# A change to a kernel

A Trainium2 kernel in raw Bass. Each change is traced through the code before it is run; then its result is given, and at the end why.

## The inputs

From the reference program:

~~~python
kernel_name = 'mk_conv_preact_d2_conv_nchw256_4965d5'
~~~

The reference program's inputs, by name, type and shape:

~~~text
x: float32 [8, 256, 56, 56]
L0_conv_dw_off_w: float32 [256, 1, 7, 7]
L0_conv_dw_off_b: float32 [256]
L0_conv_pw_off_w: float32 [18, 256, 1, 1]
L0_conv_pw_off_b: float32 [18]
L0_conv_dw_msk_w: float32 [256, 1, 7, 7]
L0_conv_dw_msk_b: float32 [256]
L0_conv_pw_msk_w: float32 [9, 256, 1, 1]
L0_conv_pw_msk_b: float32 [9]
L0_conv_weight: float32 [256, 256, 3, 3]
L0_conv_bias: float32 [256]
L1_conv_conv_w: float32 [256, 1024]
L1_conv_gamma: float32 [256]
L1_conv_beta: float32 [256]
~~~

## The kernel

This version passes the check below. Parts that the changes do not touch are left out, as marked.

~~~python
from contextlib import ExitStack
import concourse.bass as bass
from concourse import mybir
F32 = mybir.dt.float32
I32 = mybir.dt.int32
U32 = mybir.dt.uint32
ALU = mybir.AluOpType
ACT = mybir.ActivationFunctionType
B, C, H, W = 8, 256, 56, 56
P = 128
CH = C // P
HW = H * W
ROWS = 8
NG = H // ROWS
GP = ROWS * W
TROWS = 2
NT = ROWS // TROWS
TP = TROWS * W
K = 9
NO = 3 * K
KS = 7
PAD = KS // 2
WP = W + 2 * PAD
ZW = ROWS * WP
TS = H + 2
TE = -(-TS * TS // TP) * TP
GATHERS = K * NT
SLOTS = 9
# ... lines 29 to 35 stand in the diff
    tables = [nc.dram_tensor(f"table{i}", (TE, 4, C), F32, kind="Internal").ap() for i in range(2)]
    x1_d = nc.dram_tensor("x1_d", (B, C, HW), F32, kind="Internal").ap()
    y_d = nc.dram_tensor("y_d", (B, C, HW), F32, kind="Internal").ap()
    x_v = x.rearrange("b (m p) h w -> b p m (h w)", p=P)
    x1_v = x1_d.rearrange("b (m p) n -> b p m n", p=P)
    y_v = y_d.rearrange("b (m p) n -> b p m n", p=P)
    out_v = out.rearrange("b (m p) h w -> b p m (h w)", p=P)
    with ExitStack() as ctx:
        def sb(name, shape, dt=F32):
            return ctx.enter_context(nc.sbuf_tensor(name, shape, dt))
        def sem(name):
            return ctx.enter_context(nc.semaphore(name))
        w_def = sb("w_def", [P, CH, K, C])
        w_z = sb("w_z", [P, CH, KS, 2, P])
        w_l1 = sb("w_l1", [P, CH, 5, C])
# ... lines 51 to 65 left out
        pos = sb("pos", [TP, NT, NO])
        clamped = sb("clamped", [TP, NT, 2 * K])
        cell_i = sb("cell_i", [TP, NT, 2 * K], I32)
        cell_r = sb("cell_r", [TP, NT, 2 * K])
        above = sb("above", [TP, NT, 2 * K])
        cell = sb("cell", [TP, NT, 2 * K])
        frac = sb("frac", [TP, NT, 2 * K])
# ... lines 73 to 80 stand in the diff
        slots_all = sb("slots", [P, SLOTS, 4, C])
        slots = slots_all[0:TP]
# ... lines 83 to 93 stand in the diff
        st_y = sb("st_y", [P, CH, B * NG, 6])
        bn = sb("bn", [P, CH, 8])
# ... lines 96 to 109 stand in the diff
        table_written = [sem(f"table_written{i}") for i in range(2)]
        z_ready = sem("z_ready")
        z_copied = sem("z_copied")
# ... lines 113 to 117 left out
        sp_passed, dve_passed, pe_passed = sem("sp_passed"), sem("dve_passed"), sem("pe_passed")
# ... lines 119 to 125 left out
        samp_copied = sem("samp_copied")
        tap_done = sem("tap_done")
        xres_loaded = sem("xres_loaded")
        x1_ready = sem("x1_ready")
        x1_stats = sem("x1_stats")
# ... lines 131 to 137 stand in the diff
        rows_free = sem("rows_free")
        ybuf_free = sem("ybuf_free")
        y_stored = [sem(f"y_stored{i}") for i in range(2)]
# ... lines 141 to 146 left out
        out_stored = [sem(f"out_stored{m}") for m in range(CH)]
# ... lines 148 to 151 left out
        dw_tmp = x1img[:, 0, 0:2 * CH * KS * KS].rearrange("p (f c k) -> p f c k", f=2, c=CH)
        pwb_tmp = x1img[0:TP, 0, 512:512 + NO]
        grid_tmp = x1img[0:TP, 1, 0:NG * NT * NO].rearrange("p (t o) -> p t o", o=NO)
        dwb_wide = x1img[:, 0, 1024:1024 + 2 * CH * TP].rearrange("p (f c n) -> p f c n", f=2, c=CH)
        bias_row = x1img[0:TP, 0, 2048:2048 + NO]
        def gather_no(n):
# ... lines 158 to 181 stand in the diff
            sp.sem_inc(rows_free, PRIMED)
            sp.sem_inc(ybuf_free, 2)
            for dst, src in (
                (w_def[:], wdef),
                (w_l1[:, :, 0, :], wl1[0].rearrange("(m p) o -> p m o", p=P)),
# ... lines 187 to 197 left out
            ):
                sp.dma_start(dst, src).then_inc(loaded, 16)
# ... lines 200 to 202 left out
            sp.wait_ge(zero_src, 1)
            for table in tables:
                sp.dma_start(table.rearrange("(p n) s c -> p n (s c)", p=TP),
                             slots[:, SLOTS - 1:SLOTS].rearrange("p n s c -> p n (s c)")
                             .broadcast_to((TP, TE // TP, 4 * C))).then_inc(zeroed, 16)
            def norm_image(b):
                for c in range(CH):
# ... lines 210 to 222 stand in the diff
                    sp.wait_ge(rows_copied, f * 4 + 4 + PRIMED)
                    sp.wait_ge(zeroed, 2 * 16)
                    if not first_two:
                        sp.wait_ge(combined, (fb - 1) * (NG * GATHERS) + SLOTS)
                    for dy in range(2):
                        for dx in range(2):
                            first = j * (ROWS * TS) + ((1 - dy) * TS + (1 - dx))
                            span = tables[fp][bass.ds(first, ROWS * TS), 2 * dy + dx, :]
                            sp.dma_start(span.rearrange("(r e) c -> e r c", e=TS)[0:W], rows_t[:])\
                                .then_inc(table_written[fp], 16)
                if bb is not None:
                    sp.wait_ge(x1_ready, g * 2 + 2 + PRIMED)
                    sp.sem_inc(sp_passed, 1)
                    sp.dma_start(x1_v[bass.ds(bb, 1), :, :, bass.ds(j * GP, GP)]
                                 .rearrange("b p m n -> p (b m) n"),
                                 x1img[:, :, bass.ds(j * GP, GP)]).then_inc(x1_stored, 16)
# ... lines 239 to 257 stand in the diff
            sp.wait_ge(y_mm, B * CH * NG)
# ... lines 259 to 270 stand in the diff
                for m in range(CH):
                    store_half(b, m)
                for m in range(CH):
                    sp.wait_ge(out_stored[m], b * 16 + 16)
                    load_half(b + 1, m)
            for m in range(CH):
                store_half(B - 1, m)
            for m in range(CH):
                sp.wait_ge(out_stored[m], B * 16)
        @block.gpsimd
# ... lines 281 to 291 stand in the diff
                                          idx_ring[:, bass.ds(ring, 1), :].rearrange("p a n -> p (a n)"))\
                        .then_inc(idx_staged, 1)
                    pool.wait_ge(idx_staged, g * 2 + n_staged)
                stage_indices(idx_a, 1)
                pool.wait_ge(table_written[bp], bb // 2 * (NG * 64) + NG * 64)
                for n in range(GATHERS):
                    k, t = gather_no(n)
                    if n == SPLIT:
                        stage_indices(idx_b, 2)
                    buf = idx_a if n < SPLIT else idx_b
                    pool.wait_ge(combined, after_combined(g, n - SLOTS))
                    pool.sem_inc(slot_claimed, 1)
                    pool.indirect_dma_start(
                        slots[:, n % SLOTS, :, :].rearrange("p s c -> p (s c)"), None,
# ... lines 306 to 316 stand in the diff
                dve.sem_inc(primed, PRIMED)
            nc.vector.memset(zeros, 0.0).then_inc(zero_src, 1)
# ... lines 319 to 323 left out
            dve.sem_inc(combined, SLOTS)
# ... lines 325 to 343 left out
            scale = 0.5 / 16
# ... lines 345 to 350 left out
            nc.vector.tensor_tensor(w_l1[:, :, 4, :], sums[:, 1], src[0], ALU.add).then_inc(setup_dve, 1)
# ... lines 352 to 356 left out
            nc.vector.tensor_tensor(bias_row, off_ps[0:TP, 0:NO], pwb_tmp, ALU.add).then_inc(setup_dve, 1)
            dve.wait_ge(setup_dve, 6)
            nc.vector.tensor_tensor(base[:], grid_tmp,
                                    bias_row.rearrange("p (a o) -> p a o", a=1).broadcast_to((TP, NG * NT, NO)),
                                    ALU.add).then_inc(setup_dve, 1)
            dve.wait_ge(setup_dve, SETUP_DVE)
            def norm_chain(kind, stats, n):
                s, q = norm[kind], nrm[kind]
                dve.sem_inc(dve_passed, 1)
                nc.vector.bn_aggr(q[:, 0:2], stats).then_inc(s["dve"], 1)
                dve.wait_ge(s["dve"], n * 5 + 1)
                nc.vector.scalar_tensor_tensor(q[:, 1:2], q[:, 0:1], q[:, 0:1], q[:, 1:2],
                                               ALU.mult, ALU.add).then_inc(s["dve"], 1)
                dve.wait_ge(s["pe"], n + 1)
                nc.vector.tensor_copy(q[:, 2:4], stat_ps[kind]).then_inc(s["dve"], 1)
                dve.wait_ge(s["dve"], n * 5 + 3)
                nc.vector.scalar_tensor_tensor(q[:, 6:7], q[:, 2:3], q[:, 2:3], q[:, 3:4],
                                               ALU.mult, ALU.subtract).then_inc(s["dve"], 1)
                dve.wait_ge(s["std"], n + 1)
                nc.vector.reciprocal(q[:, 4:5], q[:, 7:8]).then_inc(s["dve"], 1)
                dve.wait_ge(s["dve"], n * 5 + 5)
                nc.vector.tensor_scalar(q[:, 5:6], q[:, 2:3], q[:, 4:5], -1.0,
                                        ALU.mult, ALU.mult).then_inc(s["ready"], 1)
            def norm_image(b):
                for c in range(CH):
# ... lines 382 to 386 left out
                    if c == 0:
                        dve.wait_ge(norm["n"]["done"], 2 * b + PRIMED)
                    else:
                        dve.wait_ge(norm["n"]["done"], 2 * b + 1 + PRIMED)
                    norm_chain("n", st_n[:].rearrange("p a b -> p (a b)"), b * 2 + c)
            def indices_and_weights(fb, j):
# ... lines 393 to 398 left out
                nc.vector.tensor_tensor(pos[:], off_ps[0:TP, 0:NT * NO].rearrange("p (t o) -> p t o", o=NO),
                                        base[:, bass.ds(j * NT, NT), :], ALU.add).then_inc(front_dve, 1)
# ... lines 401 to 412 left out
                nc.vector.tensor_tensor(frac[:], clamped[:], cell[:], ALU.subtract).then_inc(front_dve, 1)
                nc.vector.scalar_tensor_tensor(row_f[:], cell[:, :, 0:K], float(TS), cell[:, :, K:2 * K],
# ... lines 415 to 421 stand in the diff
                nc.vector.tensor_tensor(my[:, 1], frac[:, :, 0:K], pos[:, :, 2 * K:NO], ALU.mult)\
                    .then_inc(front_dve, 1)
                after(9)
                nc.vector.tensor_tensor(my[:, 0], frac0[:, :, 0:K], pos[:, :, 2 * K:NO], ALU.mult)\
                    .then_inc(front_dve, 1)
                after(11)
                for cy in range(2):
                    for cx in range(2):
                        dst = wt_ring[:, bass.ds(ring, 1), 2 * cy + cx, :].rearrange("p a (t k) -> p (a t) k", t=NT)
# ... lines 431 to 445 stand in the diff
                    for corner in range(1, 4):
                        for t in range(NT):
                            n = k * NT + t
                            if corner == 1:
                                dve.wait_ge(product, g * GATHERS + (n + 1))
                            else:
                                dve.wait_ge(partial, g * (2 * GATHERS) + (k * 2 * NT + (corner - 2) * NT + t + 1))
                            ins = nc.vector.scalar_tensor_tensor(
# ... lines 454 to 459 stand in the diff
                dve.wait_ge(xres_loaded, g * 16 + 16)
                for m in range(CH):
                    dst = x1img[:, m, bass.ds(j * GP, GP)]
                    nc.vector.scalar_tensor_tensor(dst, out_ps[m][:, 0:GP], bias_s[:, m:m + 1], xres[:, m, :],
                                                   ALU.add, ALU.add).then_inc(x1_ready, 1)
                for m in range(CH):
# ... lines 466 to 510 stand in the diff
            for m in range(CH):
                dve.wait_ge(bn_std, 2 * CH)
                nc.vector.reciprocal(bn[:, m, 3:4], bn[:, m, 2:3]).then_inc(bn_std, 1)
            for m in range(CH):
                dve.wait_ge(bn_std, 3 * CH)
                nc.vector.tensor_tensor(bn[:, m, 4:5], bn[:, m, 3:4], gamma_s[:, m:m + 1], ALU.mult)\
                    .then_inc(bn_std, 1)
            for m in range(CH):
                dve.wait_ge(bn_std, 4 * CH)
                nc.vector.tensor_tensor(bn[:, m, 5:6], bn[:, m, 0:1], bn[:, m, 4:5], ALU.mult).then_inc(bn_std, 1)
# ... lines 521 to 523 left out
                    .then_inc(bn_std, 1)
            with dve.Fori(0, B) as b:
# ... lines 526 to 532 stand in the diff
        def _(act):
            def std(kind, n):
                s, q = norm[kind], nrm[kind]
                act.wait_ge(s["dve"], n * 5 + 4)
                nc.scalar.activation(q[:, 7:8], q[:, 6:7], ACT.Sqrt, bias=eps_s[:, 0:1], scale=-1.0)\
                    .then_inc(s["std"], 1)
            def norm_image(b):
                for c in range(CH):
                    n = b * 2 + c
                    std("n", n)
                    act.wait_ge(norm["n"]["ready"], n + 1)
                    act.wait_ge(z_ready, b * (NG * 2) + PRIMED)
                    nc.scalar.activation(xpad[:, c, PAD:PAD + H, PAD:PAD + W],
# ... lines 546 to 552 stand in the diff
                    act.wait_ge(rows_turned, f * 4 + PRIMED)
                    for c in range(CH):
                        nc.scalar.copy(stage[:, c], xpad[:, c, bass.ds(j * ROWS + PAD, ROWS), PAD:PAD + W])\
                            .then_inc(staged, 1)
                def copy_rows(q):
                    act.wait_ge(rows_turned, f * 4 + (q + 1) + PRIMED)
                    if q == 0:
                        act.wait_ge(rows_free, f + PRIMED)
                    nc.scalar.copy(rows_t[:, 2 * q:2 * q + 2, :],
                                   rows_ps[0:W, :].rearrange("p (r c) -> p r c", r=2)).then_inc(rows_copied, 1)
                def copy_z():
                    for h in range(2):
                        act.wait_ge(z_ready, f * 2 + (h + 1) + PRIMED)
                        act.wait_ge(off_ready, f + PRIMED)
                        for kx in range(4 * h, min(4 * h + 4, KS)):
                            part = slice(32 * (kx % 4), 32 * (kx % 4) + 32)
                            ins = nc.scalar.copy(
# ... lines 570 to 581 stand in the diff
                def products(k):
                    for t in range(NT):
                        n = k * NT + t
                        act.wait_ge(gathered[n % SLOTS], g * (GATHERS // SLOTS * 16) + 16 * (n // SLOTS + 1))
                        act.wait_ge(comb_read, g * GATHERS + (n + 1))
                        nc.scalar.mul(comb[:, n % SBUFS, :], slots[:, n % SLOTS, 0, :], wts[:, 0, t, k:k + 1])\
                            .then_inc(product, 1)
                def copy_samples(k):
                    for c in range(CH):
                        if c == 0:
                            act.wait_ge(samp_ready, g * K + (k + 1))
                        else:
                            act.wait_ge(comb_read, g * GATHERS + (SBUFS + NT * (k + 1)))
                        act.wait_ge(tap_done, g * K + k + PRIMED)
                        nc.scalar.copy(samp[:, c, :], samp_ps[c][:, 0:GP]).then_inc(samp_copied, 1)
                products(0)
                for k in range(K):
# ... lines 599 to 637 stand in the diff
                    .then_inc(bn_std, 1)
            act.wait_ge(bn_std, 6 * CH)
            with act.Fori(0, B) as b:
                for m in range(CH):
                    act.wait_ge(in_y[m], b * 16 + 16)
                    y = xpad[:, m].rearrange("p h w -> p (h w)")[:, 0:HW]
# ... lines 644 to 646 left out
        def _(pe):
# ... lines 648 to 654 left out
            pe.sem_inc(comb_read, SBUFS)
            for primed in (rows_turned, off_ready, z_ready, tap_done):
                pe.sem_inc(primed, PRIMED)
            pe.wait_ge(setup_dve, SETUP_DVE)
            def stat(kind, n):
                s = norm[kind]
                pe.wait_ge(s["dve"], n * 5 + 2)
                nc.tensor.matmul(stat_ps[kind], gavg[:], nrm[kind][:, 0:2], start=True, stop=True)\
                    .then_inc(s["pe"], 1)
            def norm_image(b):
# ... lines 665 to 671 stand in the diff
                        pe.wait_ge(norm["n"]["done"], fb * 2 + 2 + PRIMED)
                        pe.wait_ge(z_copied, f * KS + PRIMED)
                    for h in range(2):
                        for c in range(CH):
                            rhs = xpad[:, c, bass.ds(j * ROWS + ky, ROWS), :].rearrange("p r w -> p (r w)")
                            ins = nc.tensor.matmul(z_ps[h][:, 0:ZW], w_z[:, c, ky, h, :], rhs,
                                                   start=(ky == 0 and c == 0), stop=(ky == KS - 1 and c == CH - 1))
                        if ky == KS - 1:
                            ins.then_inc(z_ready, 1)
# ... lines 681 to 686 stand in the diff
                        for c in range(CH):
                            ins = nc.tensor.transpose(rows_ps[0:W, r * C + c * P:r * C + (c + 1) * P],
                                                      stage[:, c, 2 * q + r, :], ident[:])
                    ins.then_inc(rows_turned, 1)
                def offsets():
                    pe.wait_ge(z_copied, f * KS + KS + PRIMED)
                    pe.wait_ge(idx_ready, f + PRIMED)
                    for t in range(NT):
                        for h in range(2):
                            ins = nc.tensor.matmul(off_ps[0:TP, t * NO:(t + 1) * NO],
                                                   z_s[:, h, t * TP:(t + 1) * TP], sel[:],
# ... lines 698 to 714 stand in the diff
                    for c in range(CH):
                        pe.wait_ge(samp_copied, g * (2 * K) + 2 * k + PRIMED)
                        for t in range(NT):
                            n = k * NT + t
                            pe.wait_ge(combined, after_combined(g, n))
                            ins = nc.tensor.transpose(samp_ps[c][:, t * TP:(t + 1) * TP],
                                                      comb[:, n % SBUFS, c * P:(c + 1) * P], ident[0:TP, 0:TP])
                            if c == CH - 1:
                                ins.then_inc(comb_read, 1)
                        if c == 0:
                            ins.then_inc(samp_ready, 1)
                def tap(k):
                    pe.wait_ge(samp_copied, g * (2 * K) + 2 * k + 2 + PRIMED)
                    if k == 0:
                        pe.wait_ge(x1_ready, g * 2 + PRIMED)
                    for m in range(CH):
                        for c in range(CH):
                            ins = nc.tensor.matmul(out_ps[m][:, 0:GP], w_def[:, c, k, m * P:(m + 1) * P],
                                                   samp[:, c, :], start=(k == 0 and c == 0),
                                                   stop=(k == K - 1 and c == CH - 1))
                    ins.then_inc(tap_done, 1)
                for k in range(K):
# ... lines 737 to 775 stand in the diff
    from concourse.bass_utils import run_bass_kernel_spmd
    a = {k: np.asarray(v) for k, v in inputs.items()}
# ... lines 778 to 813 left out
~~~

## The check

Each version is built for the chip and then run in the instruction-level simulator with its race detector on. The run must end, and the outputs must be finite and agree with the reference within bounds. A version can fail by a data race, a semaphore race, a deadlock, NaN or inf, wrong values, a read of memory that it has not written, or a refusal by the build. The simulator fills memory that was never written with NaN and refuses most reads of bytes that still belong to an earlier tile.

## Change 1, to the kernel above

~~~diff
--- before.py
+++ after.py
@@ -29,7 +29,10 @@
 SBUFS = 6
 SPLIT = 5 * NT
 UH = H // 2
+UR = ROWS // 2
 UP = UH + 2
+UCOL = 128
+RING = NG + 1
 EPS = 1e-5
 PRIMED = 1
 def build(nc, x, pw, pwb, dw, dwb, wdef, bias, wl1, gamma, beta, ident_in, sel_in, gavg_in, grid_in, out):
@@ -73,8 +76,8 @@
         frac0 = sb("frac0", [TP, NT, 2 * K])
         my = sb("my", [TP, 2, NT, K])
         row_f = sb("row_f", [TP, NT, K])
-        idx_ring = sb("idx_ring", [TP, 2 * NG, GATHERS], U32)
-        wt_ring = sb("wt_ring", [TP, 2 * NG, 4, GATHERS])
+        idx_ring = sb("idx_ring", [TP, RING, GATHERS], U32)
+        wt_ring = sb("wt_ring", [TP, RING, 4, GATHERS])
         idx_a = sb("idx_a", [TP, NT, K], U32)
         idx_b = sb("idx_b", [TP, NT, K], U32)
         wts = sb("wts", [TP, 4, NT, K])
@@ -83,11 +86,11 @@
         comb = sb("comb", [TP, SBUFS, C])
         samp = sb("samp", [P, CH, GP])
         xres = sb("xres", [P, CH, GP])
-        x1img = sb("x1img", [P, CH, HW])
+        x1img = sb("x1img", [P, CH, HW + GP])
         st_n = sb("st_n", [P, NG, 6])
         st_m = sb("st_m", [P, CH, NG, 6])
-        nrm = {k: sb(f"nrm_{k}", [P, 8]) for k in "nm"}
-        upad = sb("upad", [P, CH, UP, UP])
+        nrm = {k: sb(f"nrm_{k}", [P, 8]) for k in ("n", "m0", "m1")}
+        upad = sb("upad", [P, CH, 1 + UR * (NG + 1), UP])
         vert = sb("vert", [P, ROWS, UP])
         resized = sb("resized", [P, ROWS, W])
         ybuf = sb("ybuf", [P, 2, GP])
@@ -96,14 +99,15 @@
         banks = [ctx.enter_context(nc.psum_tensor(f"bank{i}", [P, 512], F32)) for i in range(8)]
         z_ps, out_ps, samp_ps = banks[0:2], banks[2:4], banks[4:6]
         off_ps, rows_ps = banks[6], banks[7]
-        stat_ps = {"n": off_ps[:, 496:498], "m": off_ps[:, 500:502]}
+        u_ps = off_ps[:, UCOL:UCOL + CH * UR * UH].rearrange("p (m r w) -> p m r w", m=CH, w=UH)
+        stat_ps = {"n": off_ps[:, 496:498], "m0": off_ps[:, 500:502], "m1": off_ps[:, 504:506]}
         loaded = sem("loaded")
         setup_dve = sem("setup_dve")
         setup_pe = sem("setup_pe")
         zero_src = sem("zero_src")
         zeroed = sem("zeroed")
         raw_loaded = sem("raw_loaded")
-        norm = {k: {s: sem(f"{k}_{s}") for s in ("dve", "pe", "std", "ready", "done")} for k in "nm"}
+        norm = {k: {s: sem(f"{k}_{s}") for s in ("dve", "pe", "std", "ready", "done")} for k in ("n", "m0", "m1")}
         staged = sem("staged")
         rows_turned = sem("rows_turned")
         rows_copied = sem("rows_copied")
@@ -131,7 +135,8 @@
         x1_stored = sem("x1_stored")
         u_ready = sem("u_ready")
         u_copied = sem("u_copied")
-        u_edges = sem("u_edges")
+        x1_normed = sem("x1_normed")
+        x1_extended = sem("x1_extended")
         y_mm = sem("y_mm")
         y_chain = sem("y_chain")
         y_ready = sem("y_ready")
@@ -158,24 +163,26 @@
             return n // NT, n % NT
         def after_combined(g, n):
             return g * GATHERS + (SLOTS + n + 1)
-        def schedule(eng, norm_image, groups, layer1):
+        def schedule(eng, norm_image, second_image, step):
             norm_image(0)
             with eng.Fori(0, NG) as j:
-                groups(0, None, j, 0, None)
+                step(0, None, None, j, 0, None)
             norm_image(1)
             with eng.Fori(0, NG) as j:
-                groups(1, 0, j, 1, 0)
+                step(1, 0, None, j, 1, 0)
             with eng.Fori(0, (B - 2) // 2) as pair:
                 for i in range(2):
                     b = pair * 2 + (i + 1)
                     norm_image(b + 1)
-                    layer1(b - 1)
+                    second_image(b - 1)
                     with eng.Fori(0, NG) as j:
-                        groups(b + 1, b, j, i, 1 - i)
-            layer1(B - 2)
+                        step(b + 1, b, b - 1, j, i, 1 - i)
+            second_image(B - 2)
             with eng.Fori(0, NG) as j:
-                groups(None, B - 1, j, None, 1)
-            layer1(B - 1)
+                step(None, B - 1, B - 2, j, None, 1)
+            second_image(B - 1)
+            with eng.Fori(0, NG) as j:
+                step(None, None, B - 1, j, None, None)
         block = ctx.enter_context(nc.Block())
         @block.sync
         def _(sp):
@@ -210,13 +217,19 @@
                     sp.wait_ge(norm["n"]["done"], 2 * b + c + PRIMED)
                     sp.dma_start(raw[:, :], x_v[bass.ds(b, 1), :, c, :].rearrange("b p n -> p (b n)"))\
                         .then_inc(raw_loaded, 16)
-            def groups(fb, bb, j, fp, bp):
+            def step(fb, bb, lb, j, fp, bp):
                 if bb is not None:
                     g = bb * NG + j
                     sp.wait_ge(x1_ready, g * 2 + PRIMED)
                     sp.sem_inc(sp_passed, 1)
                     sp.dma_start(xres[:], x_v[bass.ds(bb, 1), :, :, bass.ds(j * GP, GP)]
                                  .rearrange("b p m n -> p (b m) n")).then_inc(xres_loaded, 16)
+                if lb is not None:
+                    for m in range(CH):
+                        sp.wait_ge(y_ready, lb * (CH * NG) + j * CH + (m + 1) + PRIMED)
+                        sp.sem_inc(sp_passed, 1)
+                        sp.dma_start(y_v[bass.ds(lb, 1), :, m, bass.ds(j * GP, GP)]
+                                     .rearrange("b p n -> p (b n)"), ybuf[:, m, :]).then_inc(y_stored[m], 16)
                 if fb is not None:
                     f = fb * NG + j
                     first_two = isinstance(fb, int)
@@ -239,19 +252,13 @@
                 if fb is not None:
                     sp.wait_ge(table_written[fp], fb // 2 * (NG * 64) + (j * 64 + 64))
                     sp.sem_inc(rows_free, 1)
-            def y_half_stored(b, i):
-                sp.wait_ge(y_stored[i % 2], b * (NG * 16) + 16 * (i // 2 + 1))
-                sp.sem_inc(ybuf_free, 1)
-            def layer1(b):
-                for i in range(CH * NG):
-                    m, j = i // NG, i % NG
-                    sp.wait_ge(y_ready, b * (CH * NG) + (i + 1) + PRIMED)
-                    sp.dma_start(y_v[bass.ds(b, 1), :, m, j * GP:(j + 1) * GP].rearrange("b p n -> p (b n)"),
-                                 ybuf[:, i % 2, :]).then_inc(y_stored[i % 2], 16)
-                    if i:
-                        y_half_stored(b, i - 1)
-                y_half_stored(b, CH * NG - 1)
-            schedule(sp, norm_image, groups, layer1)
+                if lb is not None:
+                    for m in range(CH):
+                        sp.wait_ge(y_stored[m], lb * (NG * 16) + (j * 16 + 16))
+                        sp.sem_inc(ybuf_free, 1)
+            def second_image(b):
+                pass
+            schedule(sp, norm_image, second_image, step)
             for i in range(2):
                 sp.wait_ge(y_stored[i], B * NG * 16)
             sp.wait_ge(x1_stored, B * NG * 16)
@@ -259,12 +266,12 @@
             def load_half(b, m):
                 sp.dma_start(xpad[:, m].rearrange("p h w -> p (h w)")[:, 0:HW],
                              y_v[bass.ds(b, 1), :, m, :].rearrange("b p n -> p (b n)")).then_inc(in_y[m], 16)
-                sp.dma_start(x1img[:, m, :],
+                sp.dma_start(x1img[:, m, 0:HW],
                              x1_v[bass.ds(b, 1), :, m, :].rearrange("b p n -> p (b n)")).then_inc(in_x1[m], 16)
             def store_half(b, m):
                 sp.wait_ge(sum_done, b * CH + (m + 1))
                 sp.dma_start(out_v[bass.ds(b, 1), :, m, :].rearrange("b p n -> p (b n)"),
-                             x1img[:, m, :]).then_inc(out_stored[m], 16)
+                             x1img[:, m, 0:HW]).then_inc(out_stored[m], 16)
             for m in range(CH):
                 load_half(0, m)
             with sp.Fori(0, B - 1) as b:
@@ -281,11 +288,11 @@
         def _(pool):
             def norm_image(b):
                 pass
-            def groups(fb, bb, j, fp, bp):
+            def step(fb, bb, lb, j, fp, bp):
                 if bb is None:
                     return
                 g = bb * NG + j
-                ring = g % (2 * NG)
+                ring = g % RING
                 pool.wait_ge(idx_ready, g + 1 + PRIMED)
                 def stage_indices(buf, n_staged):
                     nc.gpsimd.tensor_copy(buf[:].rearrange("p t k -> p (t k)"),
@@ -306,11 +313,11 @@
                         tables[bp].rearrange("e s c -> e (s c)"),
                         bass.IndirectOffsetOnAxis(ap=buf[:, t, k:k + 1], axis=0),
                     ).then_inc(gathered[n % SLOTS], 16)
-            def layer1(b):
+            def second_image(b):
                 pass
             pool.wait_ge(setup_dve, SETUP_DVE)
             pool.wait_ge(zeroed, 2 * 16)
-            schedule(pool, norm_image, groups, layer1)
+            schedule(pool, norm_image, second_image, step)
         @block.vector
         def _(dve):
             for primed in (x1_ready, idx_ready, y_ready):
@@ -415,7 +422,7 @@
                                                ALU.mult, ALU.add).then_inc(front_dve, 1)
                 after(8)
                 nc.vector.tensor_scalar(frac0[:], frac[:], -1.0, 1.0, ALU.mult, ALU.add).then_inc(front_dve, 1)
-                ring = f % (2 * NG)
+                ring = f % RING
                 nc.vector.tensor_scalar(
                     idx_ring[:, bass.ds(ring, 1), :].rearrange("p a (t k) -> p (a t) k", t=NT), row_f[:],
                     float(TS + 1), None, ALU.add)
@@ -431,15 +438,18 @@
                         last = nc.vector.tensor_tensor(dst, my[:, cy], (frac if cx else frac0)[:, :, K:2 * K],
                                                        ALU.mult)
                 last.then_inc(idx_ready, 1)
-            def groups(fb, bb, j, fp, bp):
+            def step(fb, bb, lb, j, fp, bp):
                 if fb is not None and bb is None:
                     indices_and_weights(fb, j)
                 if bb is None:
+                    if lb is not None:
+                        for m in range(CH):
+                            second_layer(lb, j, m)
                     return
                 g = bb * NG + j
                 dve.wait_ge(idx_ready, g + 1 + PRIMED)
                 nc.vector.tensor_copy(wts[:].rearrange("p s t k -> p (s t k)"),
-                                      wt_ring[:, bass.ds(g % (2 * NG), 1), :, :].rearrange("p a s n -> p (a s n)"))\
+                                      wt_ring[:, bass.ds(g % RING, 1), :, :].rearrange("p a s n -> p (a s n)"))\
                     .then_inc(wts_staged, 1)
                 dve.wait_ge(wts_staged, g + 1)
                 for k in range(K):
@@ -454,6 +464,8 @@
                                 comb[:, n % SBUFS, :], slots[:, n % SLOTS, corner, :],
                                 wts[:, corner, t, k:k + 1], comb[:, n % SBUFS, :], ALU.mult, ALU.add)
                             ins.then_inc(combined if corner == 3 else partial, 1)
+                    if lb is not None and 1 <= k <= CH:
+                        second_layer(lb, j, k - 1)
                 if fb is not None:
                     indices_and_weights(fb, j)
                 dve.wait_ge(tap_done, g * K + K + PRIMED)
@@ -466,45 +478,38 @@
                     dve.wait_ge(x1_ready, g * 2 + (m + 1) + PRIMED)
                     nc.vector.bn_stats(st_m[:, m, bass.ds(j, 1), :].rearrange("p a b -> p (a b)"),
                                        x1img[:, m, bass.ds(j * GP, GP)]).then_inc(bn_chain, 1)
-            def layer1(b):
+            def second_layer(lb, j, m):
+                done = lb * (CH * NG * 3) + j * (CH * 3) + 3 * m
+                dve.wait_ge(u_copied, lb * (4 * (NG + 1) + 1) + j * 4 + 9 + PRIMED)
+                u = upad[:, m]
+                v = vert[:].rearrange("p (r two) w -> p r two w", two=2)
+                for odd in range(2):
+                    ins = nc.vector.scalar_tensor_tensor(
+                        v[:, :, odd, :], u[:, bass.ds(j * UR + 1, UR), :], 3.0,
+                        u[:, bass.ds(j * UR + 2 * odd, UR), :], ALU.mult, ALU.add)
+                ins.then_inc(y_chain, 1)
+                dve.wait_ge(y_chain, done + 1)
+                w = resized[:].rearrange("p r (c two) -> p r c two", two=2)
+                for odd in range(2):
+                    ins = nc.vector.scalar_tensor_tensor(
+                        w[:, :, :, odd], vert[:, :, 1:1 + UH], 3.0,
+                        vert[:, :, 2 * odd:2 * odd + UH], ALU.mult, ALU.add)
+                ins.then_inc(y_chain, 1)
+                dve.wait_ge(y_chain, done + 2)
+                dve.wait_ge(y_mm, lb * (CH * NG) + j * CH + (m + 1))
+                dve.wait_ge(ybuf_free, lb * (CH * NG) + j * CH + (m + 1))
+                nc.vector.tensor_tensor(ybuf[:, m, :], rows_ps[:, 0:GP],
+                                        resized[:].rearrange("p r w -> p (r w)"), ALU.add)\
+                    .then_inc(y_ready, 1)
+                dve.wait_ge(y_ready, lb * (CH * NG) + j * CH + (m + 1) + PRIMED)
+                nc.vector.bn_stats(st_y[:, m, bass.ds(lb * NG + j, 1), :].rearrange("p a b -> p (a b)"),
+                                   ybuf[:, m, :]).then_inc(y_chain, 1)
+            def second_image(b):
                 dve.wait_ge(bn_chain, b * (NG * 2) + NG * 2)
                 for m in range(CH):
-                    if m == 0:
-                        dve.wait_ge(norm["m"]["done"], 2 * b + PRIMED)
-                    else:
-                        dve.wait_ge(norm["m"]["done"], 2 * b + 1 + PRIMED)
-                    norm_chain("m", st_m[:, m].rearrange("p a b -> p (a b)"), b * 2 + m)
-                for i in range(CH * NG):
-                    m, j = i // NG, i % NG
-                    done = b * (CH * NG * 3) + i * 3
-                    if j == 0:
-                        dve.wait_ge(u_edges, b * 4 * CH + 4 * (m + 1))
-                    u = upad[:, m]
-                    half = ROWS // 2
-                    r0 = half * j
-                    v = vert[:].rearrange("p (r two) w -> p r two w", two=2)
-                    for odd in range(2):
-                        ins = nc.vector.scalar_tensor_tensor(
-                            v[:, :, odd, :], u[:, r0 + 1:r0 + 1 + half, :], 3.0,
-                            u[:, r0 + 2 * odd:r0 + 2 * odd + half, :], ALU.mult, ALU.add)
-                    ins.then_inc(y_chain, 1)
-                    dve.wait_ge(y_chain, done + 1)
-                    w = resized[:].rearrange("p r (c two) -> p r c two", two=2)
-                    for odd in range(2):
-                        ins = nc.vector.scalar_tensor_tensor(
-                            w[:, :, :, odd], vert[:, :, 1:1 + UH], 3.0,
-                            vert[:, :, 2 * odd:2 * odd + UH], ALU.mult, ALU.add)
-                    ins.then_inc(y_chain, 1)
-                    dve.wait_ge(y_chain, done + 2)
-                    dve.wait_ge(y_mm, b * (CH * NG) + (i + 1))
-                    dve.wait_ge(ybuf_free, b * (CH * NG) + (i + 1))
-                    nc.vector.tensor_tensor(ybuf[:, i % 2, :], out_ps[i % 2][:, 0:GP],
-                                            resized[:].rearrange("p r w -> p (r w)"), ALU.add)\
-                        .then_inc(y_ready, 1)
-                    dve.wait_ge(y_ready, b * (CH * NG) + (i + 1) + PRIMED)
-                    nc.vector.bn_stats(st_y[:, m, bass.ds(b * NG + j, 1), :].rearrange("p a b -> p (a b)"),
-                                       ybuf[:, i % 2, :]).then_inc(y_chain, 1)
-            schedule(dve, norm_image, groups, layer1)
+                    dve.wait_ge(x1_normed, b * (2 * NG + 2) + PRIMED)
+                    norm_chain(f"m{m}", st_m[:, m].rearrange("p a b -> p (a b)"), b)
+            schedule(dve, norm_image, second_image, step)
             dve.wait_ge(y_chain, B * CH * NG * 3)
             for m in range(CH):
                 nc.vector.bn_aggr(bn[:, m, 0:2], st_y[:, m].rearrange("p a b -> p (a b)")).then_inc(bn_std, 1)
@@ -526,7 +531,7 @@
                 for m in range(CH):
                     dve.wait_ge(relu_done, b * CH + (m + 1))
                     dve.wait_ge(in_x1[m], b * 16 + 16)
-                    nc.vector.tensor_tensor(x1img[:, m, :], x1img[:, m, :],
+                    nc.vector.tensor_tensor(x1img[:, m, 0:HW], x1img[:, m, 0:HW],
                                             xpad[:, m].rearrange("p h w -> p (h w)")[:, 0:HW], ALU.add)\
                         .then_inc(sum_done, 1)
         @block.scalar
@@ -546,7 +551,7 @@
                                          raw[:].rearrange("p (h w) -> p h w", w=W), ACT.Identity,
                                          bias=nrm["n"][:, 5:6], scale=nrm["n"][:, 4:5])\
                         .then_inc(norm["n"]["done"], 1)
-            def groups(fb, bb, j, fp, bp):
+            def step(fb, bb, lb, j, fp, bp):
                 f = None if fb is None else fb * NG + j
                 def stage_rows():
                     act.wait_ge(norm["n"]["done"], fb * 2 + 2 + PRIMED)
@@ -570,12 +575,19 @@
                                 z_s[part, h].rearrange("p (r w) -> p r w", w=W),
                                 z_ps[h][part, 0:ZW].rearrange("p (r w) -> p r w", w=WP)[:, :, kx:kx + W])
                             ins.then_inc(z_copied, 1)
-                if fb is not None:
-                    stage_rows()
+                def copy_u():
+                    act.wait_ge(u_ready, lb * (NG + 1) + (j + 2))
+                    half_rows(bass.ds(j * UR + (1 + UR), UR))
+                if lb is not None:
+                    normalise(lb, bass.ds(j * GP + GP, GP))
                 if bb is None:
-                    for q in range(4):
-                        copy_rows(q)
-                    copy_z()
+                    if fb is not None:
+                        stage_rows()
+                        for q in range(4):
+                            copy_rows(q)
+                        copy_z()
+                    if lb is not None:
+                        copy_u()
                     return
                 g = bb * NG + j
                 act.wait_ge(wts_staged, g + 1)
@@ -599,39 +611,45 @@
                     if k + 1 < K:
                         products(k + 1)
                     copy_samples(k)
+                    if lb is not None and k == 0:
+                        copy_u()
                     if fb is not None:
-                        if k < 4:
-                            copy_rows(k)
-                        if k == 7:
-                            copy_z()
-            def layer1(b):
-                for m in range(CH):
-                    n = b * 2 + m
-                    std("m", n)
-                    act.wait_ge(norm["m"]["ready"], n + 1)
-                    act.wait_ge(x1_stored, b * (NG * 16) + NG * 16)
-                    nc.scalar.activation(x1img[:, m, :], x1img[:, m, :], ACT.Identity,
-                                         bias=nrm["m"][:, 5:6], scale=nrm["m"][:, 4:5])\
-                        .then_inc(norm["m"]["done"], 1)
+                        if k == 1:
+                            stage_rows()
+                        if 2 <= k < 6:
+                            copy_rows(k - 2)
+                if fb is not None:
+                    copy_z()
+            def normalise(b, cols):
+                for m in range(CH):
+                    nc.scalar.activation(x1img[:, m, cols], x1img[:, m, cols], ACT.Identity,
+                                         bias=nrm[f"m{m}"][:, 5:6], scale=nrm[f"m{m}"][:, 4:5])\
+                        .then_inc(x1_normed, 1)
+            def half_rows(rows):
+                for m in range(CH):
+                    nc.scalar.copy(upad[:, m, rows, 1:1 + UH], u_ps[:, m]).then_inc(u_copied, 1)
+                nc.scalar.copy(upad[:, :, rows, 0:1], u_ps[:, :, :, 0:1]).then_inc(u_copied, 1)
+                nc.scalar.copy(upad[:, :, rows, UP - 1:UP], u_ps[:, :, :, UH - 1:UH]).then_inc(u_copied, 1)
+            def second_image(b):
+                act.wait_ge(x1_stored, b * (NG * 16) + NG * 16)
+                for m in range(CH):
+                    std(f"m{m}", b)
+                for m in range(CH):
+                    act.wait_ge(norm[f"m{m}"]["ready"], b + 1)
+                    nc.scalar.copy(x1img[:, m, HW:HW + GP].rearrange("p (a n) -> p a n", a=UR),
+                                   x1img[:, m:m + 1, HW - 2 * W:HW].broadcast_to((P, UR, 2 * W)))\
+                        .then_inc(x1_extended, 1)
+                normalise(b, slice(0, GP))
+                act.wait_ge(x1_extended, b * CH + CH)
                 act.wait_ge(y_ready, b * (CH * NG) + PRIMED)
-                for m in range(CH):
-                    e = b * (4 * CH) + 4 * m
-                    for h in range(2):
-                        act.wait_ge(u_ready, b * 4 + (2 * m + h + 1))
-                        nc.scalar.copy(upad[:, m, 1 + h * UH // 2:1 + (h + 1) * UH // 2, 1:1 + UH],
-                                       z_ps[h][:, 0:UH * UH // 2].rearrange("p (r w) -> p r w", w=UH))\
-                            .then_inc(u_copied, 1)
-                    act.wait_ge(u_copied, b * 4 + (2 * m + 2))
-                    nc.scalar.copy(upad[:, m, 1:1 + UH, 0:1], upad[:, m, 1:1 + UH, 1:2]).then_inc(u_edges, 1)
-                    nc.scalar.copy(upad[:, m, 1:1 + UH, UP - 1:UP], upad[:, m, 1:1 + UH, UH:UH + 1])\
-                        .then_inc(u_edges, 1)
-                    act.wait_ge(u_edges, e + 2)
-                    nc.scalar.copy(upad[:, m, 0, :], upad[:, m, 1, :]).then_inc(u_edges, 1)
-                    nc.scalar.copy(upad[:, m, UP - 1, :], upad[:, m, UH, :]).then_inc(u_edges, 1)
-            for primed in (norm["n"]["done"], norm["m"]["done"], rows_copied, z_copied, samp_copied):
+                act.wait_ge(u_ready, b * (NG + 1) + 1)
+                half_rows(slice(1, 1 + UR))
+                act.wait_ge(u_copied, b * (4 * (NG + 1) + 1) + 4 + PRIMED)
+                nc.scalar.copy(upad[:, :, 0, :], upad[:, :, 1, :]).then_inc(u_copied, 1)
+            for primed in (norm["n"]["done"], x1_normed, u_copied, rows_copied, z_copied, samp_copied):
                 act.sem_inc(primed, PRIMED)
             act.wait_ge(setup_dve, 1)
-            schedule(act, norm_image, groups, layer1)
+            schedule(act, norm_image, second_image, step)
             act.wait_ge(bn_std, CH)
             for m in range(CH):
                 nc.scalar.activation(bn[:, m, 2:3], bn[:, m, 1:2], ACT.Sqrt, bias=eps_s[:, 0:1], scale=1.0)\
@@ -665,7 +683,7 @@
                 pe.wait_ge(idx_ready, b * NG + PRIMED)
                 for c in range(CH):
                     stat("n", b * 2 + c)
-            def groups(fb, bb, j, fp, bp):
+            def step(fb, bb, lb, j, fp, bp):
                 f = None if fb is None else fb * NG + j
                 def z_rows(ky):
                     if ky == 0:
@@ -681,6 +699,8 @@
                 def turn_rows(q):
                     if q == 0:
                         pe.wait_ge(staged, f * 2 + 2)
+                        if lb is not None:
+                            pe.wait_ge(y_ready, lb * (CH * NG) + j * CH + CH + PRIMED)
                     pe.wait_ge(rows_copied, f * 4 + q + PRIMED)
                     pe.sem_inc(pe_passed, 1)
                     for r in range(2):
@@ -698,17 +718,34 @@
                                                    start=(h == 0), stop=(h == 1))
                     ins.then_inc(off_ready, 1)
                 def front(i):
-                    if fb is None:
+                    if fb is None or i < 0:
                         return
                     if i < KS:
                         z_rows(i)
                     if i < 4:
                         turn_rows(i)
-                    if i == K - 1:
+                def second_rows():
+                    half_rows(lb, j + 1, bass.ds(j * GP + GP, GP))
+                def second_layer(m):
+                    if m == 0:
+                        if fb is not None:
+                            pe.wait_ge(rows_copied, f * 4 + PRIMED)
+                        pe.wait_ge(y_ready, lb * (CH * NG) + j * CH + PRIMED)
+                    else:
+                        pe.wait_ge(y_ready, lb * (CH * NG) + j * CH + 1 + PRIMED)
+                    for c in range(CH):
+                        ins = nc.tensor.matmul(rows_ps[:, 0:GP], w_l1[:, c, 0, m * P:(m + 1) * P],
+                                               x1img[:, c, bass.ds(j * GP, GP)], start=(c == 0), stop=(c == CH - 1))
+                    ins.then_inc(y_mm, 1)
+                if bb is None:
+                    if fb is not None:
+                        for i in range(KS):
+                            front(i)
                         offsets()
-                if bb is None:
-                    for i in range(K):
-                        front(i)
+                    if lb is not None:
+                        second_rows()
+                        for m in range(CH):
+                            second_layer(m)
                     return
                 g = bb * NG + j
                 def turn_samples(k):
@@ -737,39 +774,34 @@
                     turn_samples(k)
                     if k >= 1:
                         tap(k - 1)
-                    front(k)
+                    if lb is not None:
+                        if k == 0:
+                            second_rows()
+                        if k < CH:
+                            second_layer(k)
+                    front(k - 2)
                 tap(K - 1)
-            def layer1(b):
-                for m in range(CH):
-                    stat("m", b * 2 + m)
-                pe.wait_ge(norm["m"]["done"], b * 2 + 2 + PRIMED)
-                xi = x1img[:].rearrange("p m (r a w d) -> p m a d r w", a=2, d=2, w=UH)
-                for m in range(CH):
-                    for h in range(2):
-                        if m:
-                            pe.wait_ge(u_copied, b * 4 + (h + 1))
-                        rows = slice(h * UH // 2, (h + 1) * UH // 2)
-                        for i in range(4 * CH):
-                            q, c = i // CH, i % CH
-                            ins = nc.tensor.matmul(z_ps[h][:, 0:UH * UH // 2],
-                                                   w_l1[:, c, 1 + q, m * P:(m + 1) * P],
-                                                   xi[:, c, q // 2, q % 2, rows, :],
-                                                   start=(i == 0), stop=(i == 4 * CH - 1))
-                        ins.then_inc(u_ready, 1)
-                for i in range(CH * NG):
-                    m, j = i // NG, i % NG
-                    if i < 2:
-                        pe.wait_ge(y_ready, b * (CH * NG) + PRIMED)
-                    else:
-                        pe.wait_ge(y_ready, b * (CH * NG) + (i - 1) + PRIMED)
-                    for c in range(CH):
-                        ins = nc.tensor.matmul(out_ps[i % 2][:, 0:GP], w_l1[:, c, 0, m * P:(m + 1) * P],
-                                               x1img[:, c, j * GP:(j + 1) * GP], start=(c == 0), stop=(c == CH - 1))
-                    ins.then_inc(y_mm, 1)
-                pe.wait_ge(u_copied, b * 4 + 4)
-                pe.wait_ge(y_ready, b * (CH * NG) + CH * NG + PRIMED)
-                pe.sem_inc(pe_passed, 1)
-            schedule(pe, norm_image, groups, layer1)
+                if fb is not None:
+                    offsets()
+            def half_rows(b, piece, cols):
+                pe.wait_ge(x1_normed, b * (2 * NG + 2) + piece * 2 + 2 + PRIMED)
+                if isinstance(piece, int):
+                    pe.wait_ge(u_copied, b * (4 * (NG + 1) + 1) + PRIMED)
+                else:
+                    pe.wait_ge(u_copied, b * (4 * (NG + 1) + 1) + piece * 4 + 1 + PRIMED)
+                for m in range(CH):
+                    for i in range(4 * CH):
+                        q, c = i // CH, i % CH
+                        pix = x1img[:, c, cols].rearrange("p (r a w d) -> p a d r w", a=2, d=2, w=UH)
+                        ins = nc.tensor.matmul(off_ps[:, UCOL + m * UR * UH:UCOL + (m + 1) * UR * UH],
+                                               w_l1[:, c, 1 + q, m * P:(m + 1) * P], pix[:, q // 2, q % 2],
+                                               start=(i == 0), stop=(i == 4 * CH - 1))
+                ins.then_inc(u_ready, 1)
+            def second_image(b):
+                for m in range(CH):
+                    stat(f"m{m}", b)
+                half_rows(b, 0, slice(0, GP))
+            schedule(pe, norm_image, second_image, step)
 def kernel(**inputs):
     import numpy as np
     import concourse.bacc as bacc
~~~

### Trace

1. Hunks in order.
 - Constants: UR=4, UCOL=128, RING=8.
 - `idx_ring` and `wt_ring` go from 14 entries to 8.
 - `x1img` gains GP columns; `nrm` and its semaphores split into m0/m1; `upad` becomes [P,2,33,30].
 - `u_ps` is placed in bank 6, columns 128:352; m1 statistics go to 504:506.
 - `u_edges` is replaced by `x1_normed` and `x1_extended`.
 - `schedule`: `step(fb, bb, lb, ...)` now runs layer two of image lb beside layer one of bb; one trailing loop is added.
 - SP: y stores move into the step. Pool: ring modulus. DVE: `second_layer(lb, j, m)` after k=1 and k=2.
 - ACT: `normalise`, `copy_u`, `half_rows`; row staging moves to k=1, row copies to k=2..5, `copy_z` to the end.
 - PE: half rows into bank 6, the main product into `rows_ps`, `front(k - 2)`, `offsets()` last.

2. Space. `x1img` +3584 bytes, `upad` +720, `nrm` +32, `idx_ring` -864, `wt_ring` -3456. Net +16 bytes, which is negligible. Bank 6 holds 0:108, 128:352, 496:498, 500:502 and 504:506, all disjoint and below 512.

3. Is a ring of 8 enough? Step (fb=1, bb=0, j=0) writes f=7 in slot 7 and reads g=0 in slot 0. At f=8, slot 0 is overwritten in the step with g=1. DVE writes after combining all of g=1, whose gathers Pool issued after staging both halves of g=0. Live entries are f-7..f, exactly 8. Closed by DVE's `product` waits.

4. Half-resolution geometry. GP=448 splits into r=4, a=2, w=28, d=2. Piece p lands in `upad` rows 1+4p..4+4p. `second_layer` at j reads rows 4j..4j+5: piece j, the row before, and the first of piece j+1. At j=6 it reads row 29, the first of piece 7, made from columns HW:HW+448. Those are four copies of the last two image rows (112*4=448), giving a replicated bottom edge. Row 0 copies row 1, and the side columns come from `u_ps` columns 0 and 27. The values match the old padding.

5. `u_copied` counts. A piece gives 4, row zero 1: 8*4+1=33 per image. DVE needs pieces 0..j+1, so 4(j+2)+1=4j+9 plus PRIMED, as written. PE for piece j+1 waits for 4(j+1)+1, which includes row zero. `u_ready` is 8 per image, piece j+1 being count j+2. `x1_normed` is 16 per image, and piece*2+2 matches. Chain counts: DVE gives `s["dve"]` five per norm with n=b, and `std`, `pe` and `ready` one each. All agree.

6. `x1img` reuse. Could DVE overwrite column block j of lb too early? Its x1 write follows both `second_layer` calls, which waited on `y_mm` for both m, so PE has read block j; half rows of block j were read earlier on PE. ACT normalises block j+1 in step j, and DVE writes it only in step j+1. SP's store of the raw block: ACT waits `x1_stored` at b*112+112 before `std`, and DVE's m chain needs `std`. The extension is copied from raw columns before normalisation, and `x1_extended` is waited on. The previous extension's readers finished before ACT passed its last `u_ready` wait. Closed.

7. Are the scales in `nrm` rewritten under ACT? DVE waits `x1_normed` at b*16+PRIMED, meaning all 16 activations of the earlier image. ACT waits for `ready` on both m before piece 0. The m1 chain does not wait for piece 0 of this image, so `std` on both first is no cycle.

8. Bank 6 collisions. The Trainium skill's PSUM page makes any two engines in one bank and quadrant a collision, even at other columns.
 - DVE reads offsets at a step's end. PE's next `second_rows` follows `turn_samples(0)`, which waits on `combined` of the new group; that comes after the DVE read.
 - ACT `copy_u` runs after k=0; PE `offsets()` waits for `z_copied`, posted by later ACT copies. The skill calls ACT's queue strict FIFO.
 - The last step's `copy_u` against the next statistics: DVE waited for its `u_copied` before any chain, and PE's `stat` waits on the chain.
 - DVE's reads of m0 and m1 statistics precede `ready`, then `x1_normed`, then PE's piece 0. The m1 matmul waits for m1's second count, issued after m0's chain.
 - ACT against DVE reads: DVE reads offsets only after `off_ready`, itself behind `z_copied`.
 No pair is left unordered.

9. `first_mm` clearing. Each bank 6 group (two offset matmuls, eight half-row matmuls, one statistic) is contiguous on PE, so no open sum loses its bits.

10. Bank 7. `second_layer(0)` waits for `rows_copied` at f*4+PRIMED; m=1 waits for the first `y_ready`; `turn_rows(0)` waits for both results. With fb None, the last transposed rows were copied before `z_copied`, on which PE's last `offsets()` waited. Closed.

11. Deadlock, first full step (fb=2, bb=1, lb=0, j=0). ACT normalises, makes products 0..7 (product 7 needs two comb releases beyond the six primed, from `turn_samples(0)`), copies samples 0, then `copy_u`. PE: samples 0, half rows, main m=0, samples 1, tap 0, then m=1 awaiting `y_ready`. DVE finishes n=7, obtains `u_copied`, `y_mm` and a primed `ybuf_free`, and posts. ACT products for n=8..11 need six releases, and `turn_samples(1)` supplies them. DVE finishes k=2 and m=1. PE at k=2 then passes `turn_rows(0)`, since staging was done at ACT k=1. Copying q at ACT k=q+2 matches `front(q)`. No cycle.

12. End of that step. PE posts `z_ready` in `front(6)` at k=8. ACT copies samples 8, then z; PE runs tap 8, then `offsets()`; DVE waits for `off_ready`, then tap completion. A middle step j=3 repeats this with `ybuf_free` thresholds 7 and 8: 2 primed plus 2 per earlier step gives 8. SP issues the residual load before its y waits, so x1 can finish. Last trip j=6 needs 14, and 2+12=14 exists.

13. Work buffers. `y_chain` gives three per call, 6 per step, 42 per image. `vert` is rewritten after its reader's count, `resized` after `y_ready`, `ybuf[m]` after its store and bn_stats. `upad` piece 0 of the next image waits for `y_ready` at b*14+PRIMED. The trailing loop with lb=7 calls only layer two and uses no undefined f or g.

14. Final phase. SP waits for all y and x1 stores and `y_mm`=112 before reloading `x1img[:, m, 0:HW]`; half-row reads precede the last `y_mm` on PE. `out_ps` and `z_ps` have lost their second-layer users, so dropping those waits leaves nothing exposed.

15. Operands. The ScalarE copies read PSUM or SBUF in fp32 with at most three free dims, legal for that engine; the half-row and main matmul outputs are 112 and 448 columns, each in one bank. The purpose of the `*_passed` increments is not guessed at.

16. Weighing. No fault was found. The riskiest new access is PE's half-row write into bank 6 beside the offset read; `pe.wait_ge(combined, after_combined(g, n))` in `turn_samples(0)` closes it. The forecast is a pass, the residual risk being an indirect ordering or a builder rule.

Verdict before the run: it passes the check (chance of passing: 82 in 100).

### Result

The version passed the check.

## Why change 1 passed

A near version deadlocked:

~~~text
DeadlockException: Deadlock detected!
simulate(): machine quiescent with 21 timeline(s) still parked — deadlock:
  core 0 I-1928: parked on SemWait { wait: SyncWait { sync_type: semaphore, id: 105, ant_name: Some("raw_loaded"), wait_mode: sem_ge_imm, wait_value: Some(16), wait_reg: None }, receive_overhead_ns: 7 }
  core 0 I-5172: parked on SemWait { wait: SyncWait { sync_type: semaphore, id: 106, ant_name: Some("n_dve"), wait_mode: sem_ge_imm, wait_value: Some(4), wait_reg: None }, receive_overhead_ns: 8 }
[cut]
~~~

From that version to this one:

~~~diff
--- before.py
+++ after.py
@@ -647,4 +647,6 @@
                 act.wait_ge(u_copied, b * (4 * (NG + 1) + 1) + 4 + PRIMED)
                 nc.scalar.copy(upad[:, :, 0, :], upad[:, :, 1, :]).then_inc(u_copied, 1)
+            for primed in (norm["n"]["done"], x1_normed, u_copied, rows_copied, z_copied, samp_copied):
+                act.sem_inc(primed, PRIMED)
             act.wait_ge(setup_dve, 1)
             schedule(act, norm_image, second_image, step)
~~~

The most fragile point is the first raw load. SP waits with `sp.wait_ge(norm["n"]["done"], 2 * b + c + PRIMED)`, which at b=0, c=0 asks for 1. ACT posts to that semaphore through its normalising activation, and that activation needs the raw data and statistics. Only `act.sem_inc(primed, PRIMED)`, run before `schedule(act, ...)`, supplies the 1.

The near version lacks just that loop. Its message shows a wait for `raw_loaded` at 16, so the first load never completed: SP's wait for 1 stands directly before that load, and nothing else can post the 1. It also shows a wait for `n_dve` at 4, the value `std("n", 0)` asks for with `n * 5 + 4`. DVE cannot have started the chain, since its own `dve.wait_ge(norm["n"]["done"], 2 * b + PRIMED)` before `norm_chain` also asks for 1; its wait on the raw data stands in left-out lines. The cut message does not print SP's own wait.

Change 1 rewrites this loop. It adds `x1_normed` for DVE's `b * (2 * NG + 2) + PRIMED`, and `u_copied` for PE's first half rows and DVE's `+ 9 + PRIMED`. Without those two alone, later waits would fall one short (not run). The rule comes from the code: a wait with `+ PRIMED` needs one increment beyond those of the work, posted before the cycle starts.

The trace in hindsight. The forecast was right, but no step checked who posts PRIMED. Step 5 wrote the offset into its counts, and step 1 passed over the changed priming loop. Steps 6 to 8 and 10 to 13 give the orderings and progress that the pass rests on.

Step 11 is false in "need six releases, and `turn_samples(1)` supplies them". One `turn_samples` call posts NT = 4 to `comb_read`. Product n=11 waits for 12 in the group, six beyond the primed SBUFS; four come from `turn_samples(0)` and two from `turn_samples(1)`. The conclusion stands.

The result settles step 16's doubt about a builder rule, and shows no race or deadlock in the simulator. It does not settle the orderings on the chip. Step 15 leaves the purpose of the `*_passed` increments open.

To carry over. When a change adds semaphores whose waits include an initial offset such as `+ PRIMED`, find the line that posts that offset on the owning engine before the first dependent work, and check that each new name is in it.
